# A change to a kernel

A Trainium2 kernel in raw Bass. Each change is traced through the code before it is run; then its result is given, and at the end why.

## The inputs

From the reference program:

~~~python
kernel_name = 'mk_adaln_ffn_d1_seqx_r4_6849df'
_drawn_inputs = setup_inputs
def setup_inputs(seed: int=0):
    np.random.seed(seed)
    _w = jnp.asarray
    def _rec_inputs():
        import jax
        import jax.numpy as jnp
        _rk = jax.random.key(seed)
        x = -7.109e-05 + 0.9999 * jax.random.normal(jax.random.fold_in(_rk, 1), (8, 256, 512), jnp.float32)
        _lenS = 256 - jax.random.randint(jax.random.fold_in(_rk, 7), (8,), 0, max(1, 256 // 4) + 1, jnp.int32)
        _lenS2 = 256 - jax.random.randint(jax.random.fold_in(_rk, 8), (8,), 0, max(1, 256 // 4) + 1, jnp.int32)
        itok_B_0_6 = jax.random.randint(jax.random.fold_in(_rk, 11), (8,), 0, 7, jnp.int32)
        return (x, itok_B_0_6)
    x, itok_B_0_6 = _rec_inputs()
    def _L0_cond_setup():
        import jax, jax.numpy as jnp
        import numpy as np
        B, T, D_IN, D_OUT = (16, 512, 512, 512)
        N_ADAPTERS, RANK = (8, 16)
        key = jax.random.key(seed)
        k_x, k_w, k_a, k_b, k_s, k_idx = jax.random.split(key, 6)
        x = jax.random.normal(k_x, (B, T, D_IN), dtype=jnp.float32)
        W = jax.random.normal(k_w, (D_OUT, D_IN), dtype=jnp.float32) * (1.0 / np.sqrt(D_IN))
        A = jax.random.normal(k_a, (N_ADAPTERS, RANK, D_IN), dtype=jnp.float32) * 0.02
        Bm = jax.random.normal(k_b, (N_ADAPTERS, D_OUT, RANK), dtype=jnp.float32) * 0.02
        scalings = jnp.ones((N_ADAPTERS,), dtype=jnp.float32)
        adapter_idx = jax.random.randint(k_idx, (B,), 0, N_ADAPTERS, dtype=jnp.int32)
        return {'x': x, 'W': W, 'A': A, 'Bm': Bm, 'scalings': scalings, 'adapter_idx': adapter_idx}
    _L0_cond_all = _L0_cond_setup()
    _L0_cond_in = {k: v for k, v in _L0_cond_all.items() if k in ('W', 'A', 'Bm', 'scalings')}
    del _L0_cond_all
    def _L0_ffn_setup():
        import jax, jax.numpy as jnp
        import numpy as np
        B, S, D = (4, 512, 512)
        E, K, M = (8, 2, 256)
        key = jax.random.key(seed)
        k0, k1, k2, k3, k4 = jax.random.split(key, 5)
        d_scale = D ** (-0.5)
        m_scale = M ** (-0.5)
        return {'x': jax.random.normal(k0, (B, S, D), jnp.float32), 'w_gate': jax.random.normal(k1, (D, E), jnp.float32) * d_scale, 'wi_0': jax.random.normal(k2, (E, D, M), jnp.float32) * d_scale, 'wi_1': jax.random.normal(k3, (E, D, M), jnp.float32) * d_scale, 'wo': jax.random.normal(k4, (E, M, D), jnp.float32) * m_scale}
    _L0_ffn_all = _L0_ffn_setup()
    _L0_ffn_in = {k: v for k, v in _L0_ffn_all.items() if k in ('w_gate', 'wi_0', 'wi_1', 'wo')}
    del _L0_ffn_all
    return {'x': x, 'itok_B_0_6': itok_B_0_6, 'L0_cond_W': _L0_cond_in['W'], 'L0_cond_A': _L0_cond_in['A'], 'L0_cond_Bm': _L0_cond_in['Bm'], 'L0_cond_scalings': _L0_cond_in['scalings'], 'L0_ffn_w_gate': _L0_ffn_in['w_gate'], 'L0_ffn_wi_0': _L0_ffn_in['wi_0'], 'L0_ffn_wi_1': _L0_ffn_in['wi_1'], 'L0_ffn_wo': _L0_ffn_in['wo']}
def setup_inputs(seed=0):
    import zlib
    import numpy as np
    out = dict(_drawn_inputs(seed))
    spreads = {'L0_cond_scalings': (1.0, 0.543)}
    factors = {}
    for name, (base, spread) in spreads.items():
        noise = np.random.default_rng([zlib.crc32(name.encode()), seed]).standard_normal(out[name].shape)
        drawn = base * np.exp(spread * noise) if base else spread * noise
        out[name] = jnp.asarray(drawn.astype(out[name].dtype))
    for name, factor in factors.items():
        out[name] = (out[name] * factor).astype(out[name].dtype)
    return out
~~~

## The kernel

This version passes the check below. Parts that the changes do not touch are left out, as marked.

~~~python
import numpy as np
import concourse.bass as bass
from concourse import mybir
from concourse.alu_op_type import AluOpType as ALU
F32, F32R = mybir.dt.float32, mybir.dt.float32r
BF16, I32, U32 = mybir.dt.bfloat16, mybir.dt.int32, mybir.dt.uint32
ACT = mybir.ActivationFunctionType
AX = mybir.AxisListType
P = 128
BATCHES, SEQ, D = 8, 256, 512
TOKENS = BATCHES * SEQ
KD = D // P
ADAPTERS, RANK = 8, 16
EXPERTS, TOP, M = 8, 2, 256
KM = M // P
GROUPS = 3
AROWS = GROUPS * 2 * RANK
ROWS = AROWS + 2 * EXPERTS
THIRD = 2 * RANK
PIECES = KD + KM
PAIRS = PIECES // 2
BLOCKS = TOKENS // P
ENTRIES = BLOCKS * TOP
TILES = TOP * TOKENS // P + EXPERTS - 1
VALUES = 5
Y_RING, Y_SLOTS = 3, 4
B_RING = 3
WARM, FILL = 8, 7
ORDER = (0, 1, 3, 2, 4, 5, 6, 7)
EARLY_PAIRS = 5 * PAIRS
SCRATCH = 4096
FIRST_TILE = [TILES - min(TILES, (min(EXPERTS - e, TOP) * TOKENS + (P - 1) * (EXPERTS - e)) // P) for e in range(EXPERTS)]
FIRST_TILE[EXPERTS - 1] = TILES - BLOCKS
FIRST_TILE[EXPERTS - 2] = TILES - 2 * BLOCKS
C_EXPERT = 0
C_THR = C_EXPERT + EXPERTS
C_TILE = C_THR + BLOCKS
C_BASE = C_TILE + 40
C_SUM = C_BASE + 40
C_BLOCK = C_SUM + BLOCKS * EXPERTS
C_ROW = C_BLOCK + ENTRIES
C_GATE = C_ROW + 1
C_ADAPTER = C_GATE + EXPERTS
C_SAME = C_ADAPTER + 1
C_IOTA = C_SAME + 2 * RANK
C_TILE2 = C_IOTA + 2 * P
C_UPPER = C_TILE2 + 2 * TILES
C_INDEX = C_UPPER + P
C_SCALING = C_INDEX + BATCHES
C_W_GATE = C_SCALING + ADAPTERS
C_ALL = C_W_GATE + KD * EXPERTS
L_IDENT, L_PAD, L_ALL = 0, P, P + 40
def constants(adapter, scalings, w_gate):
    c = np.zeros((P, C_ALL), np.float32)
    c[:, C_EXPERT:C_EXPERT + EXPERTS] = np.arange(EXPERTS)
    c[:, C_THR:C_THR + BLOCKS] = np.arange(BLOCKS) * P
    c[:, C_TILE:C_TILE + 40] = np.arange(40)
    c[:, C_BASE + 1:C_BASE + 40] = 16 + 16 * (np.arange(39) // 2)
# ... lines 59 to 61 left out
    c[AROWS:ROWS, C_GATE:C_GATE + EXPERTS] = np.tile(np.eye(EXPERTS), (2, 1))
# ... lines 63 to 74 left out
def build(nc, xT, x, wT, w, a_all, b_rows, b_all, experts, consts, late_consts, zeros, out):
    y_rows = nc.dram_tensor("y_rows", (TOKENS, D), F32).ap()
    b_parts = nc.dram_tensor("b_parts", (2, ADAPTERS, RANK, D), F32).ap()
    start = nc.sbuf_base + (-nc.sbuf_base) % 64
    def size(shape, dt):
        n = {BF16: 2}.get(dt, 4)
        for s in shape[1:]:
            n *= s
        return n + (-n) % 32
    top = [start]
    def put(name, shape, dt, at=None):
        if at is None:
            at = top[0]
            top[0] += size(shape, dt)
        return nc.alloc_sbuf_tensor_at(name, shape, dt, offset=at)
# ... lines 90 to 95 left out
        at = start + 3 * one_expert + b * 2 * KD * SEQ * 4
# ... lines 97 to 114 left out
    assert top[0] <= start + 3 * one_expert
    top[0] = start + 7 * one_expert
    wt_hi = put("wt_hi", [P, KD, D], F32R)
    wt_raw = put("wt_raw", [P, KD, D], F32, top[0])
    wt_lo = put("wt_lo", [P, KD, D], F32R)
    y_sb = put("y_sb", [P, Y_SLOTS, D], F32)
    assert top[0] <= end_weights
    top[0] = end_weights
    lconst = put("lconst", [P, L_ALL], F32)
    ident, pad_row = lconst[:, L_IDENT:L_IDENT + P], lconst[:, L_PAD:L_PAD + TILES]
    idx_s = put("idx_s", [P, TILES], I32)
    idx_g = put("idx_g", [P, TILES], I32)
    w_tile = put("w_tile", [P, TILES], F32)
    expert_i = put("expert_i", [1, TILES], I32)
    wait_i = put("wait_i", [1, TILES], I32)
    silu_in = put("silu_in", [P, 1], F32)
    shared = top[0]
    yg = put("yg", [P, 2, D], F32)
    yt_hi = put("yt_hi", [P, 2, KD, P], F32R)
    yt_lo = put("yt_lo", [P, 2, KD, P], F32R)
    inter = put("inter", [P, M], F32)
    it_hi = put("it_hi", [P, 2, KM, P], F32R)
    it_lo = put("it_lo", [P, 2, KM, P], F32R)
    scaled = put("scaled", [P, 2, D], F32)
    assert top[0] <= nc.sbuf_usable_end
    top[0] = shared
    sconst = put("sconst", [P, C_ALL], F32)
    a_hl_at = top[0]
    a_hl = put("a_hl", [P, 2, KD, ROWS], F32R)
    b_st = put("b_st", [AROWS, B_RING, D], F32R)
    xl_at = top[0]
# ... lines 146 to 157 left out
    best = put("best", [P, BLOCKS, 8], F32)
    best_at = put("best_at", [P, BLOCKS, 8], U32)
    best_f = put("best_f", [P, BLOCKS, TOP], F32)
    onehot = put("onehot", [P, ENTRIES, EXPERTS], F32)
    chosen = put("chosen", [P, BLOCKS, EXPERTS], BF16)
    gap = put("gap", [P, BLOCKS], F32)
    gap_exp = put("gap_exp", [P, BLOCKS], F32)
    gap_den = put("gap_den", [P, BLOCKS], F32)
    weight = put("weight", [P, BLOCKS, TOP], F32)
    rest = put("rest", [P, ENTRIES], F32)
    rest2 = put("rest2", [P, ENTRIES], F32)
    vals = put("vals", [P, VALUES, ENTRIES], BF16)
    count = put("count", [P, EXPERTS, BLOCKS], F32)
    upto = put("upto", [P, EXPERTS, BLOCKS], F32)
    slot = put("slot", [P, EXPERTS, BLOCKS], F32)
    more = put("more", [P, EXPERTS, BLOCKS], F32)
    n_tiles = put("n_tiles", [P, EXPERTS], F32)
    tile_end = put("tile_end", [P, EXPERTS], F32)
    tile_base = put("tile_base", [P, EXPERTS], F32)
    end_abs = put("end_abs", [P, EXPERTS], F32)
    spare = put("spare", [P, 1], F32)
    one8 = put("one8", [P, EXPERTS], F32)
    picked = put("picked", [P, BLOCKS, TOP, EXPERTS], F32)
    slot_f = put("slot_f", [P, ENTRIES], F32)
    slot_i = put("slot_i", [P, ENTRIES], I32)
    slot_q = put("slot_q", [P, ENTRIES], I32)
    slot_r = put("slot_r", [P, ENTRIES], I32)
    slot_p = put("slot_p", [P, ENTRIES], I32)
    q_16 = put("q_16", [P, ENTRIES], BF16)
    r_16 = put("r_16", [P, ENTRIES], BF16)
    expert_f = put("expert_f", [1, TILES], F32)
    wait_f = put("wait_f", [1, TILES], F32)
    assert top[0] <= nc.sbuf_usable_end, (top[0], nc.sbuf_usable_end)
    cmp_t = put("cmp_t", [1, TILES, EXPERTS - 1], F32, xl_at)
    sums = put("sums", [P, VALUES, TILES], F32, a_hl_at)
    idx_f = put("idx_f", [P, TILES], F32, a_hl_at + 832)
    def const(c, n, rows=P):
        return sconst[0:rows, c:c + n]
    wg = const(C_W_GATE, KD * EXPERTS).rearrange("p (k e) -> p k e", k=KD)
    adapter_b = const(C_INDEX, BATCHES).bitcast(I32)
    scal_b = const(C_SCALING, ADAPTERS, AROWS)
    bank = [nc.alloc_psum_tensor(f"bank{i}", [P, 512], F32) for i in range(8)]
    ps_y = bank[0:Y_RING]
    ps_xa = [bank[3][0:ROWS, 0:SEQ], bank[4][0:ROWS, 0:SEQ]]
    ps_log = [bank[5 + i][:, 0:2 * EXPERTS].rearrange("p (j e) -> p j e", j=2) for i in range(2)]
    ps_g = bank[6][:, 64:64 + EXPERTS]
    ps_gate = bank[6][0:2 * RANK, 128:128 + BATCHES * EXPERTS]
    ps_wg = bank[7][:, 0:KD * EXPERTS]
    ps_rank = bank[7][:, 0:BLOCKS * EXPERTS]
    ps_count = bank[7][:, 256:256 + BLOCKS * EXPERTS]
    ps_list = bank[7][:, 0:VALUES * TILES]
    ps_h, ps_o = [bank[0], bank[1]], [bank[4], bank[5]]
    ps_yt, ps_it = bank[2], bank[3]
    S = nc.alloc_semaphore
    const_in, late_in = S("const_in"), S("late_in")
    w_nat_in, b_nat_in, a_in = S("w_nat_in"), S("b_nat_in"), S("a_in")
    wt_in = [S(f"wt_in{k}") for k in range(KD)]
    x_in = [None] + [S(f"x_in{b}") for b in range(1, BATCHES)]
    x0_in = [S("x0_in0"), S("x0_in1")]
    b_rows_in, b_stored = S("b_rows_in"), S("b_stored")
    b_first_in = [S(f"b_first_in{i}") for i in range(B_RING)]
    b_in = [S(f"b_in{i}") for i in range(B_RING)]
    pair_in = [[S(f"pair_in{e}_{i}") for i in range(PAIRS)] for e in range(EXPERTS)]
    y_stored = [S(f"y_stored{i}") for i in range(Y_SLOTS)]
    out_is_x = S("out_is_x")
    yg_in = [S("yg_in0"), S("yg_in1")]
    added = [S("added0"), S("added1")]
    wait_carried = S("wait_carried")
# ... lines 226 to 233 left out
    y_done, y_copied = S("y_done"), S("y_copied")
# ... lines 235 to 244 left out
    def known(i):
        return isinstance(i, int)
    def ok(i):
        return not known(i) or 0 <= i < TILES
    def steps(engine, body):
        for t in range(-2, T0):
            body(t, t % 2)
        with engine.Fori(T0 // 2, (T1 + 1) // 2) as q:
            body(q * 2, 0)
            body(q * 2 + 1, 1)
        for t in range(T1, TILES + 3):
            body(t, t % 2)
    def landed(t, par):
        return (t - par) * 8 + 16
    def pair(u):
        return ORDER[u // PAIRS], u % PAIRS
    def late_pair(t):
        u = EARLY_PAIRS + t - 1 if known(t) else None
        return u if known(t) and t >= 1 and u < EXPERTS * PAIRS else None
    def x_parts(b):
        return b + 2
    def hi(e, i, n=1):
        if not known(e):
            return weights[:, bass.ds(e, 1), i:i + n].rearrange("p e i n -> p (e i n)")
        return weights[:, e, i:i + n].rearrange("p i n -> p (i n)")
    def lo(e, i, n=1):
        return hi(e, PIECES + i, n)
    def loaded(e, i, n=1):
        return raw[e][:, i:i + n].rearrange("p i n -> p (i n)")
    block = nc.Block()
    with block:
        @block.sync
        def _(sp):
            def load_x(b):
                sp.dma_start(x_raw[b][:], xT[b]).then_inc(x_in[b], 16)
            def load_x0(half):
                k = slice(2 * half, 2 * half + 2)
                sp.dma_start(x_raw[0][:, k], xT[0, :, k]).then_inc(x0_in[half], 16)
            def load_wt(k):
                sp.dma_start(wt_raw[:, k], wT[k]).then_inc(wt_in[k], 16)
            def load_pair(e, i):
                sp.dma_start(loaded(e, 2 * i, 2), experts[i][e]).then_inc(pair_in[e][i], 16)
            def load_expert(e):
                for i in range(PAIRS):
                    load_pair(e, i)
            def store_y(tb):
                sp.wait_ge(y_copied, tb + 1)
                sp.dma_start(y_rows[tb * P:(tb + 1) * P, :], y_sb[:, tb % Y_SLOTS]).then_inc(y_stored[tb % Y_SLOTS], 16)
            def start_out(part):
                rows = slice(part * 2 * P, (part + 1) * 2 * P)
                sp.dma_start(out[rows, :], x[rows, :]).then_inc(out_is_x, 16)
            def load_b(b):
                a = sp.value_load(adapter_b[0:1, b:b + 1], min_val=0, max_val=ADAPTERS - 1)
                for part, rows in enumerate((slice(0, 2 * THIRD), slice(2 * THIRD, AROWS))):
                    n = (rows.stop - rows.start) // RANK
                    sp.dma_start(b_st[rows, b].bitcast(F32), b_parts[part, bass.ds(a, 1)].to_broadcast([n, RANK, D])).then_inc(b_first_in[b], 16)
            load_x0(0)
            load_wt(0)
            load_wt(1)
            load_x0(1)
            load_wt(2)
            load_wt(3)
            load_x(1)
            sp.dma_start(b_raw[:], b_rows).then_inc(b_rows_in, 16)
            sp.dma_start(a_raw[:], a_all).then_inc(a_in, 16)
            sp.dma_start(sconst[:], consts).then_inc(const_in, 16)
            sp.dma_start(w_nat[:], w).then_inc(w_nat_in, 16)
            sp.dma_start(b_nat[:], b_all).then_inc(b_nat_in, 16)
            load_x(2)
            sp.wait_ge(b_lo_done, 1)
            for part in range(2):
                sp.dma_start(b_parts[part].rearrange("a r n -> (a r) n"), b_hl[:, part].bitcast(F32)).then_inc(b_stored, 16)
            load_x(3)
            load_x(4)
            load_x(5)
            sp.wait_ge(const_in, 16)
            sp.wait_ge(b_stored, 32)
            for b in range(B_RING):
                load_b(b)
# ... lines 324 to 335 left out
            store_y(5)
            sp.wait_ge(y_done, 6)
            load_expert(3)
            start_out(3)
# ... lines 340 to 348 left out
            start_out(7)
            sp.wait_ge(list_done, 1)
            load_expert(2)
            sp.wait_ge(y_done, 12)
            load_expert(4)
            for tb in range(12, BLOCKS):
                store_y(tb)
            sp.wait_ge(y_done, BLOCKS)
            sp.wait_ge(xa_done, BATCHES)
            sp.wait_ge(b_stored, 32)
            for i in range(Y_SLOTS):
                sp.wait_ge(y_stored[i], 16 * BLOCKS // Y_SLOTS)
            for u in range(EARLY_PAIRS, EXPERTS * PAIRS):
                sp.wait_ge(t_yt, u - EARLY_PAIRS + 1)
                load_pair(*pair(u))
            for i in range(2):
                sp.wait_ge(added[i], 16 + 16 * len(range(i, TILES, 2)))
        @block.scalar
        def _(act):
            def split_x0(half):
                k = slice(2 * half, 2 * half + 2)
                act.wait_ge(x0_in[half], 16)
                nc.scalar.copy(x_hi[0][:, k], x_raw[0][:, k]).then_inc(x_hi_done, 1)
            def split_wt(k):
                act.wait_ge(wt_in[k], 16)
                nc.scalar.copy(wt_hi[:, k], wt_raw[:, k]).then_inc(wt_hi_done, 1)
            def split_x(b):
                act.wait_ge(x_in[b], 16)
                nc.scalar.copy(x_hi[b][:], x_raw[b][:]).then_inc(x_hi_done, 1)
            def scale_xa(b):
                act.wait_ge(xa_done, b + 1)
                if b >= 2:
                    act.wait_ge(logits_done, b - 1)
                    act.wait_ge(xa_lo_done, b - 1)
                nc.scalar.activation(xl[:, b % 2], ps_xa[b % 2], ACT.Copy, scale=scal[:, b:b + 1]).then_inc(xl_done, 1)
                nc.scalar.activation(xa_st[:, b], ps_xa[b % 2][0:AROWS], ACT.Copy, scale=scal[0:AROWS, b:b + 1]).then_inc(xa_hi_done, 1)
            def split_pair(u):
                e, i = pair(u)
                act.wait_ge(pair_in[e][i], 16)
                nc.scalar.copy(hi(e, 2 * i, 2), loaded(e, 2 * i, 2)).then_inc(w_hi_done, 1)
            def copy_y(tb):
                act.wait_ge(y_done, tb + 1)
                if tb >= Y_SLOTS:
                    act.wait_ge(y_stored[tb % Y_SLOTS], 16 * (tb // Y_SLOTS))
                nc.scalar.copy(y_sb[:, tb % Y_SLOTS], ps_y[tb % Y_RING][:]).then_inc(y_copied, 1)
            split_x0(0)
            split_wt(0)
# ... lines 396 to 399 left out
            split_x(1)
            act.wait_ge(a_in, 16)
            nc.scalar.copy(a_cat[:, :, :, 0, :], a_raw[:]).then_inc(a_hi_done, 1)
            act.wait_ge(b_rows_in, 16)
            nc.scalar.copy(b_hl[:, 0], b_raw[:]).then_inc(b_hi_done, 1)
            split_x(2)
            act.wait_ge(w_gate_done, 1)
            for s in range(2):
                final = nc.scalar.copy(a_hl[:, s, :, AROWS:AROWS + EXPERTS], ps_wg.rearrange("p (k e) -> p k e", k=KD))
            final.then_inc(w_gate_hi, 1)
            split_x(3)
            act.wait_ge(scal_done, 1)
            scale_xa(0)
            scale_xa(1)
# ... lines 414 to 427 left out
            copy_y(5)
            act.wait_ge(gap_done, 1)
            nc.scalar.activation(gap_exp[:], gap[:], ACT.Exp).then_inc(gap_exp_done, 1)
            u = 3
# ... lines 432 to 436 left out
            assert u == EARLY_PAIRS
            act.wait_ge(late_in, 16)
            nc.scalar.activation(silu_in[:], lconst[:, 0:1], ACT.Silu)
            def step(t, par):
                if ok(t - 1):
                    act.wait_ge(t_up, t)
                    if not (known(t) and t - 1 < 1):
                        act.wait_ge(t_it, t - 1)
                    nc.scalar.activation(inter[:], ps_h[(par + 1) % 2][:, 0:M], ACT.Silu).then_inc(t_silu, 1)
                if ok(t + 1):
                    act.wait_ge(t_yt, t + 2)
                    if not (known(t) and t < 1):
                        act.wait_ge(t_up, t)
                    nc.scalar.copy(yt_hi[:, (par + 1) % 2], ps_yt[:].rearrange("p (k n) -> p k n", k=KD)).then_inc(t_yt_hi, 1)
                if ok(t - 2):
                    act.wait_ge(t_down, t - 1)
                    if not (known(t) and t - 2 < 2):
                        act.wait_ge(added[par], (t - par) * 8)
                    i = slice(t - 2, t - 1) if known(t) else bass.ds(t - 2, 1)
                    nc.scalar.activation(scaled[:, par], ps_o[par][:], ACT.Copy, scale=w_tile[:, i]).then_inc(t_scaled, 1)
                if ok(t - 1):
                    act.wait_ge(t_it, t)
                    if not (known(t) and t - 1 < 2):
                        act.wait_ge(t_down, t - 2)
                    nc.scalar.copy(it_hi[:, (par + 1) % 2], ps_it[:, 0:M].rearrange("p (k n) -> p k n", k=KM)).then_inc(t_it_hi, 1)
                if late := late_pair(t):
                    split_pair(late)
            steps(act, step)
        @block.vector
        def _(dve):
            chained = [0]
            def chain(ins):
                chained[0] += 1
                ins.then_inc(dve_chain, 1)
                dve.wait_ge(dve_chain, chained[0])
            V = nc.vector
# ... lines 473 to 475 left out
            def low(out, whole, high):
                return V.tensor_tensor(out, whole, high.bitcast(F32), ALU.subtract)
            def split_x0(half):
                k = slice(2 * half, 2 * half + 2)
                dve.wait_ge(x_hi_done, half + 1)
                low(x_lo[0][:, k], x_raw[0][:, k], x_hi[0][:, k]).then_inc(x_lo_done, 1)
            def split_wt(k):
                dve.wait_ge(wt_hi_done, k + 1)
                low(wt_lo[:, k], wt_raw[:, k], wt_hi[:, k]).then_inc(wt_lo_done, 1)
            def split_x(b):
                dve.wait_ge(x_hi_done, x_parts(b))
                low(x_lo[b][:], x_raw[b][:], x_hi[b][:]).then_inc(x_lo_done, 1)
            def split_pair(u):
                e, i = pair(u)
                dve.wait_ge(w_hi_done, u + 1)
                low(lo(e, 2 * i, 2), loaded(e, 2 * i, 2), hi(e, 2 * i, 2)).then_inc(w_lo_done, 1)
            def split_xa(b):
                dve.wait_ge(xa_hi_done, b + 1)
                rows = slice(THIRD, 2 * THIRD)
                low(xa_st[rows, b], xl[rows, b % 2], xa_st[rows, b]).then_inc(xa_lo_done, 1)
            def choose(b):
                dve.wait_ge(logits_done, b + 1)
                log = ps_log[b % 2]
                V.max(best[:, 2 * b], log[:, 0])
                chain(V.max(best[:, 2 * b + 1], log[:, 1]))
                V.max_index(best_at[:, 2 * b], best[:, 2 * b], log[:, 0])
                V.max_index(best_at[:, 2 * b + 1], best[:, 2 * b + 1], log[:, 1]).then_inc(choice_done, 1)
# ... lines 503 to 521 left out
            chain(V.tensor_tensor(scal_oh[:], scal_oh[:], scal_b.unsqueeze(1).to_broadcast(shape), ALU.mult))
            V.tensor_reduce(scal[0:AROWS], scal_oh[:], AX.X, ALU.add).then_inc(scal_done, 1)
            dve.wait_ge(b_hi_done, 1)
            low(b_hl[:, 1], b_raw[:], b_hl[:, 0]).then_inc(b_lo_done, 1)
# ... lines 526 to 529 left out
            for s in range(2):
                final = low(a_hl[:, s, :, AROWS + EXPERTS:ROWS], ps_wg.rearrange("p (k e) -> p k e", k=KD), a_hl[:, s, :, AROWS:AROWS + EXPERTS])
            final.then_inc(w_gate_lo, 1)
            dve.wait_ge(gate_product, 2)
            V.tensor_copy(gate[0:2 * RANK].rearrange("p b e -> p (b e)"), ps_gate).then_inc(gate_copied, 1)
# ... lines 535 to 542 left out
            split_x(7)
            V.tensor_copy(upper[:], const(C_UPPER, P)).then_inc(setup_done, 1)
            V.tensor_copy(iota2[:], const(C_IOTA, 2 * P))
            V.tensor_copy(tile2[:], const(C_TILE2, 2 * TILES))
# ... lines 547 to 558 left out
            dve.wait_ge(choice_done, BATCHES)
            V.tensor_tensor(gap[:], best[:, :, 1], best[:, :, 0], ALU.subtract).then_inc(gap_done, 1)
            chain(V.tensor_copy(best_f[:], best_at[:, :, 0:TOP]))
            shape = [P, ENTRIES, EXPERTS]
            chain(V.tensor_tensor(onehot[:], best_f[:].rearrange("p t k -> p (t k)").unsqueeze(2).to_broadcast(shape),
                                  const(C_EXPERT, EXPERTS).unsqueeze(1).to_broadcast(shape), ALU.is_equal))
            hot = onehot[:].rearrange("p (t k) e -> p t k e", k=TOP)
            V.tensor_tensor(chosen[:], hot[:, :, 0], hot[:, :, 1], ALU.add).then_inc(chosen_done, 1)
            dve.wait_ge(gap_exp_done, 1)
            chain(V.tensor_scalar(gap_den[:], gap_exp[:], 1.0, None, ALU.add))
            chain(V.reciprocal(weight[:, :, 0], gap_den[:]))
            chain(V.tensor_tensor(weight[:, :, 1], gap_exp[:], weight[:, :, 0], ALU.mult))
            flat = weight[:].rearrange("p t k -> p (t k)")
            chain(V.tensor_copy(vals[:, 2], flat))
            chain(V.tensor_tensor(rest[:], flat, vals[:, 2], ALU.subtract))
            chain(V.tensor_copy(vals[:, 3], rest[:]))
            chain(V.tensor_tensor(rest2[:], rest[:], vals[:, 3], ALU.subtract))
            V.tensor_copy(vals[:, 4], rest2[:])
            dve.wait_ge(rank_done, 1)
            chain(V.tensor_copy(count[:], ps_count.rearrange("p (t e) -> p e t", e=EXPERTS)))
            chain(V.tensor_tensor_scan(upto[:].rearrange("p e t -> p (e t)"), const(C_SUM, BLOCKS * EXPERTS),
                                       count[:].rearrange("p e t -> p (e t)"), 0.0, ALU.mult, ALU.add))
            shape = [P, EXPERTS, BLOCKS]
            chain(V.tensor_tensor(more[:], upto[:, :, BLOCKS - 1:BLOCKS].to_broadcast(shape),
                                  const(C_THR, BLOCKS).unsqueeze(1).to_broadcast(shape), ALU.is_gt))
            V.tensor_tensor(slot[:], upto[:], count[:], ALU.subtract)
            chain(V.tensor_reduce(n_tiles[:], more[:], AX.X, ALU.add))
            chain(V.tensor_tensor_scan(tile_end[:], one8[:], n_tiles[:], 0.0, ALU.mult, ALU.add))
            V.tensor_tensor(tile_base[:], tile_end[:], n_tiles[:], ALU.subtract)
            chain(V.tensor_scalar(spare[:], tile_end[:, EXPERTS - 1:EXPERTS], -1.0, float(TILES), ALU.mult, ALU.add))
            V.tensor_tensor(end_abs[:], tile_end[:], spare[:].to_broadcast([P, EXPERTS]), ALU.add)
            chain(V.tensor_tensor(tile_base[:], tile_base[:], spare[:].to_broadcast([P, EXPERTS]), ALU.add))
            chain(V.tensor_scalar(tile_base[:], tile_base[:], float(P), None, ALU.mult))
            chain(V.tensor_tensor(slot[:], slot[:], tile_base[:].unsqueeze(2).to_broadcast(shape), ALU.add))
            chain(V.tensor_tensor(slot[:], slot[:], ps_rank.rearrange("p (t e) -> p e t", e=EXPERTS), ALU.add))
            for k in range(TOP):
                final = V.tensor_tensor(picked[:, :, k], hot[:, :, k], slot[:].rearrange("p e t -> p t e"), ALU.mult)
            chain(final)
            chain(V.tensor_reduce(slot_f[:], picked[:].rearrange("p t k e -> p (t k) e"), AX.X, ALU.add))
            chain(V.tensor_copy(slot_i[:], slot_f[:]))
            V.tensor_scalar(slot_q[:], slot_i[:], 7, None, ALU.logical_shift_right)
            V.tensor_scalar(slot_r[:], slot_i[:], P - 1, None, ALU.bitwise_and)
            chain(V.tensor_scalar(slot_p[:], slot_i[:], 7, 1, ALU.logical_shift_right, ALU.bitwise_and))
            V.tensor_tensor(vals[:, 0], const(C_BLOCK, ENTRIES), slot_p[:], ALU.subtract)
            V.tensor_copy(q_16[:], slot_q[:])
            V.tensor_copy(r_16[:], slot_r[:])
            chain(V.tensor_tensor(vals[:, 1], const(C_ROW, 1).to_broadcast([P, ENTRIES]), slot_r[:], ALU.subtract))
            def is_slot(out, table, n, at):
                shape = [P, ENTRIES // 2, n, 2]
                return V.tensor_tensor(out, table.rearrange("p (n two) -> p n two", two=2).unsqueeze(1).to_broadcast(shape),
                                       at.rearrange("p (i two) -> p i two", two=2).unsqueeze(2).to_broadcast(shape), ALU.is_equal)
            chain(is_slot(q_eq[:], tile2[:], TILES, q_16[:]))
            shape = [P, ENTRIES // 2, TILES, 2]
            for v in range(VALUES):
                V.tensor_tensor(q_val[:, :, v], q_eq[:], vals[:, v].rearrange("p (i two) -> p i two", two=2).unsqueeze(2).to_broadcast(shape), ALU.mult)
            is_slot(r_eq[:], iota2[:], P, r_16[:]).then_inc(onehots_done, 1)
            shape = [1, TILES, EXPERTS - 1]
            chain(V.tensor_tensor(cmp_t[:], const(C_TILE, TILES, 1).unsqueeze(2).to_broadcast(shape),
                                  end_abs[0:1, 0:EXPERTS - 1].unsqueeze(1).to_broadcast(shape), ALU.is_ge))
            chain(V.tensor_reduce(expert_f[:], cmp_t[:], AX.X, ALU.add))
            V.memset(wait_f[:, 0:1], 0.0)
            chain(V.tensor_tensor(wait_f[:, 1:TILES], expert_f[:, 1:TILES], expert_f[:, 0:TILES - 1], ALU.not_equal))
            chain(V.tensor_scalar(wait_f[:], wait_f[:], 16.0, None, ALU.mult))
            chain(V.tensor_tensor(wait_f[:], wait_f[:], const(C_BASE, TILES, 1), ALU.add))
            V.tensor_copy(wait_i[:], wait_f[:])
            V.tensor_copy(expert_i[:], expert_f[:]).then_inc(tables_done, 1)
            for u in range(2 * PAIRS):
                split_pair(u)
            dve.wait_ge(list_done, 1)
            dve.wait_ge(late_in, 16)
            chain(V.tensor_copy(sums[:].rearrange("p v t -> p (v t)"), ps_list))
            V.tensor_tensor(w_tile[:], sums[:, 2], sums[:, 3], ALU.add)
            chain(V.scalar_tensor_tensor(idx_f[:], sums[:, 0], float(P), sums[:, 1], ALU.mult, ALU.add))
            chain(V.tensor_tensor(idx_f[:], idx_f[:], pad_row, ALU.add))
            V.tensor_tensor(w_tile[:], w_tile[:], sums[:, 4], ALU.add)
            chain(V.tensor_copy(idx_s[:], idx_f[:]))
            V.tensor_scalar(idx_g[:], idx_s[:], TOKENS - 1, None, ALU.bitwise_and).then_inc(tables_done, 1)
            for u in range(2 * PAIRS, EARLY_PAIRS):
                split_pair(u)
            def step(t, par):
                if ok(t - 1):
                    dve.wait_ge(t_silu, t)
                    V.tensor_tensor(inter[:], inter[:], ps_h[(par + 1) % 2][:, M:2 * M], ALU.mult).then_inc(t_inter, 1)
                if ok(t + 1):
                    dve.wait_ge(t_yt_hi, t + 2)
                    s = (par + 1) % 2
                    low(yt_lo[:, s], ps_yt[:].rearrange("p (k n) -> p k n", k=KD), yt_hi[:, s]).then_inc(t_yt_lo, 1)
                if ok(t - 1):
                    dve.wait_ge(t_it_hi, t)
                    s = (par + 1) % 2
                    low(it_lo[:, s], ps_it[:, 0:M].rearrange("p (k n) -> p k n", k=KM), it_hi[:, s]).then_inc(t_it_lo, 1)
                if late := late_pair(t):
                    split_pair(late)
            steps(dve, step)
        @block.gpsimd
        def _(pool):
            def carry_wait():
                pool.sem_inc(wait_carried, 1)
            def adapter_of(b):
                return pool.value_load(adapter_b[0:1, b:b + 1], min_val=0, max_val=ADAPTERS - 1)
            def gather_a(b):
                a = adapter_of(b)
                if b >= 2:
                    pool.wait_ge(xa_done, b - 1)
                shape = [P, KD, GROUPS, 2 * RANK]
                picked_a = a_cat[:, :, bass.ds(a, 1)].rearrange("p k a c r -> p k a (c r)").to_broadcast(shape)
                nc.gpsimd.tensor_copy(a_hl[:, b % 2, :, 0:AROWS].rearrange("p k (g c) -> p k g c", g=GROUPS), picked_a.bitcast(F32)).then_inc(a_ready, 1)
            def load_b(b):
                a = adapter_of(b)
                pool.wait_ge(y_done, 2 * (b - B_RING + 1))
                for part, rows in enumerate((slice(0, 2 * THIRD), slice(2 * THIRD, AROWS))):
                    n = (rows.stop - rows.start) // RANK
                    pool.dma_start(b_st[rows, b % B_RING].bitcast(F32), b_parts[part, bass.ds(a, 1)].to_broadcast([n, RANK, D])).then_inc(b_in[b % B_RING], 16)
            pool.wait_ge(const_in, 16)
            pool.wait_ge(a_lo_done, 1)
            for b in range(BATCHES):
                gather_a(b)
            pool.dma_start(lconst[:], late_consts).then_inc(late_in, 16)
            for i in range(2):
                pool.dma_start(out[TOKENS + i * P:TOKENS + (i + 1) * P], zeros[i * P:(i + 1) * P]).then_inc(added[i], 16)
            pool.wait_ge(b_stored, 32)
            for b in range(B_RING, BATCHES):
                load_b(b)
            for i in range(Y_SLOTS):
                pool.wait_ge(y_stored[i], 16 * BLOCKS // Y_SLOTS)
            pool.wait_ge(tables_done, 2)
            def gather(t):
                s = t % 2
                if t >= 2:
                    pool.wait_ge(t_yt, t - 1)
                carry_wait()
                pool.indirect_dma_start(yg[:, s], None, y_rows, bass.IndirectOffsetOnAxis(idx_g[:, t:t + 1], 0)).then_inc(yg_in[s], 16)
            def scatter(t):
                s = t % 2
                pool.wait_ge(t_scaled, t + 1)
                if t == 0:
                    pool.wait_ge(out_is_x, 16 * BLOCKS // 2)
                pool.wait_ge(added[s], 16 + 16 * (t // 2))
                if t >= 1:
                    before = pool.value_load(wait_i[0:1, t:t + 1], min_val=16, max_val=16 * TILES)
                    pool.wait_ge(added[1 - s], before)
                carry_wait()
                pool.indirect_dma_start(out, bass.IndirectOffsetOnAxis(idx_s[:, t:t + 1], 0), scaled[:, s], None,
                                        compute_op=ALU.add).then_inc(added[s], 16)
            gather(0)
            gather(1)
# ... lines 705 to 710 left out
        def _(pe):
            mm = nc.tensor.matmul
            def first_product(b):
                pe.wait_ge(x_lo_done, x_parts(b))
                pe.wait_ge(a_ready, b + 1)
                if b >= 2:
                    pe.wait_ge(xa_hi_done, b - 1)
                for k in range(KD):
                    mm(ps_xa[b % 2], a_hl[:, b % 2, k], x_hi[b][:, k], start=(k == 0), stop=False)
                    final = mm(ps_xa[b % 2], a_hl[:, b % 2, k], x_lo[b][:, k], start=False, stop=(k == KD - 1))
                final.then_inc(xa_done, 1)
            def base(b, j, chunks=range(KD), passes=(0, 1, 2)):
                tb = 2 * b + j
                if b > 0 and chunks[0] == 0:
                    pe.wait_ge(x_lo_done, x_parts(b))
                    if tb >= Y_RING:
                        pe.wait_ge(y_copied, tb - Y_RING + 1)
                cols = slice(j * P, (j + 1) * P)
                for k in chunks:
                    for n in passes:
                        mm(ps_y[tb % Y_RING][:], (x_lo if n == 2 else x_hi)[b][:, k, cols], (wt_lo if n == 1 else wt_hi)[:, k],
                           start=(k == 0 and n == 0), stop=False)
            def base0_high(k):
                pe.wait_ge(x_hi_done, k // 2 + 1)
                pe.wait_ge(wt_hi_done, k + 1)
                base(0, 0, (k,), (0,))
                base(0, 1, (k,), (0,))
            def base0_low(k):
                pe.wait_ge(x_lo_done, k // 2 + 1)
                pe.wait_ge(wt_lo_done, k + 1)
                base(0, 0, (k,), (1, 2))
                base(0, 1, (k,), (1, 2))
            def delta(b, j):
                if j == 0:
                    pe.wait_ge(xa_lo_done, b + 1)
                    if b < B_RING:
                        pe.wait_ge(b_first_in[b], 32)
                    else:
                        pe.wait_ge(b_in[b % B_RING], 32 * (b // B_RING))
                mm(ps_y[(2 * b + j) % Y_RING][:], xa_st[:, b, j * P:(j + 1) * P], b_st[:, b % B_RING], start=False, stop=True).then_inc(y_done, 1)
            def logits(b):
                pe.wait_ge(xl_done, b + 1)
                if b >= 2:
                    pe.wait_ge(choice_done, b - 1)
                for j in range(2):
                    final = mm(ps_log[b % 2][:, j], xl[:, b % 2, j * P:(j + 1) * P], gate[:, b], start=True, stop=True)
                final.then_inc(logits_done, 1)
            def gate_chunk(c):
                for k in range(KD):
                    final = mm(ps_wg[:, c * EXPERTS:(c + 1) * EXPERTS], w_nat[:, k, c * P:(c + 1) * P], wg[:, k],
                               start=(k == 0), stop=(k == KD - 1))
                if c == KD - 1:
                    final.then_inc(w_gate_done, 1)
            pe.wait_ge(ones_done, 1)
            for _ in range(WARM):
# ... lines 766 to 784 left out
            for k in range(KD):
                final = mm(ps_g, b_nat[:, k], wg[:, k], start=(k == 0), stop=(k == KD - 1))
            final.then_inc(gate_product, 1)
            base(1, 0, (3,))
            pe.wait_ge(gate_copied, 1)
            for b in range(BATCHES):
                final = mm(ps_gate[:, b * EXPERTS:(b + 1) * EXPERTS], select[:, b], g_all[:], start=True, stop=True)
            final.then_inc(gate_product, 1)
            pe.wait_ge(w_gate_lo, 1)
            first_product(0)
# ... lines 795 to 821 left out
            all_chosen = chosen[:].rearrange("p t e -> p (t e)")
            mm(ps_rank, upper[:], all_chosen, start=True, stop=True)
            mm(ps_count, ones[:], all_chosen, start=True, stop=True).then_inc(rank_done, 1)
            base(3, 0)
            base(3, 1)
            delta(3, 0)
            delta(3, 1)
            for b in range(4, BATCHES):
                base(b, 0)
                base(b, 1)
                if b == 5:
                    pe.wait_ge(onehots_done, 1)
                    for i in range(ENTRIES):
                        final = mm(ps_list, r_eq[:, i // 2, :, i % 2], q_val[:, i // 2, :, :, i % 2].rearrange("p v t -> p (v t)"), start=(i == 0), stop=(i == ENTRIES - 1))
                    final.then_inc(list_done, 1)
                delta(b, 0)
                delta(b, 1)
            def split(e):
                pe.wait_ge(w_lo_done, PAIRS * (ORDER.index(e) + 1))
            for _ in range(FILL):
                for k in range(KD):
                    mm(bank[6][:], wt_hi[:, k, 0:P], wt_hi[:, k], start=True, stop=True)
            pe.wait_ge(tables_done, 1)
            pe.wait_ge(late_in, 16)
            def expert_of(t):
                i = slice(t, t + 1) if known(t) else bass.ds(t, 1)
                return pe.value_load(expert_i[0:1, i], min_val=0, max_val=EXPERTS - 1)
            def step(t, par):
                if ok(t):
                    if known(t):
                        for e in range(EXPERTS):
                            if min(FIRST_TILE[e], T0 - 1) == t:
                                split(e)
                    e_up = expert_of(t)
                if ok(t - 2):
                    e_down = expert_of(t - 2)
                    pe.wait_ge(t_it_lo, t - 1)
                    if not (known(t) and t - 2 < 2):
                        pe.wait_ge(t_scaled, t - 3)
                    for k in range(KM):
                        mm(ps_o[par][:], it_hi[:, par, k], hi(e_down, KD + k), start=(k == 0), stop=False)
                        mm(ps_o[par][:], it_lo[:, par, k], hi(e_down, KD + k), start=False, stop=False)
                        final = mm(ps_o[par][:], it_hi[:, par, k], lo(e_down, KD + k), start=False, stop=(k == KM - 1))
                    final.then_inc(t_down, 1)
                if ok(t + 1):
                    s = (par + 1) % 2
# ... lines 868 to 870 left out
                    for k in range(KD):
                        final = nc.tensor.transpose(ps_yt[:, k * P:(k + 1) * P], yg[:, s, k * P:(k + 1) * P], ident)
                    final.then_inc(t_yt, 1)
                if ok(t - 1):
                    pe.wait_ge(t_inter, t)
                    if not (known(t) and t - 1 < 1):
                        pe.wait_ge(t_it_lo, t - 1)
                    for k in range(KM):
                        final = nc.tensor.transpose(ps_it[:, k * P:(k + 1) * P], inter[:, k * P:(k + 1) * P], ident)
                    final.then_inc(t_it, 1)
                if ok(t):
                    pe.wait_ge(t_yt_lo, t + 1)
                    if not (known(t) and t < 2):
                        pe.wait_ge(t_inter, t - 1)
                    for k in range(KD):
                        mm(ps_h[par][:], yt_hi[:, par, k], hi(e_up, k), start=(k == 0), stop=False)
                        mm(ps_h[par][:], yt_lo[:, par, k], hi(e_up, k), start=False, stop=False)
                        final = mm(ps_h[par][:], yt_hi[:, par, k], lo(e_up, k), start=False, stop=(k == KD - 1))
                    final.then_inc(t_up, 1)
            steps(pe, step)
def kernel(**inputs):
# ... lines 892 to 913 left out
    for name, v in arrays.items():
        v = np.ascontiguousarray(v)
        given[f"in_{name}"] = v
        aps[name] = nc.dram_tensor(f"in_{name}", v.shape, mybir.dt.from_np(v.dtype), kind="ExternalInput").ap()
    out = nc.dram_tensor("out_0", (TOKENS + 2 * P, D), F32, kind="ExternalOutput").ap()
# ... lines 919 to 922 left out
~~~

## The check

Each version is built for the chip and then run in the instruction-level simulator with its race detector on. The run must end, and the outputs must be finite and agree with the reference within bounds. A version can fail by a data race, a semaphore race, a deadlock, NaN or inf, wrong values, a read of memory that it has not written, or a refusal by the build. The simulator fills memory that was never written with NaN and refuses most reads of bytes that still belong to an earlier tile.

## Change 1, to the kernel above

~~~diff
--- before.py
+++ after.py
@@ -25,7 +25,8 @@
 VALUES = 5
 Y_RING, Y_SLOTS = 3, 4
 B_RING = 3
-WARM, FILL = 8, 7
+WARM = 8
+EARLY_TILES = 4
 ORDER = (0, 1, 3, 2, 4, 5, 6, 7)
 EARLY_PAIRS = 5 * PAIRS
 SCRATCH = 4096
@@ -127,6 +128,7 @@
     w_tile = put("w_tile", [P, TILES], F32)
     expert_i = put("expert_i", [1, TILES], I32)
     wait_i = put("wait_i", [1, TILES], I32)
+    need_i = put("need_i", [1, EARLY_TILES * Y_SLOTS], I32)
     silu_in = put("silu_in", [P, 1], F32)
     shared = top[0]
     yg = put("yg", [P, 2, D], F32)
@@ -170,6 +172,10 @@
     count = put("count", [P, EXPERTS, BLOCKS], F32)
     upto = put("upto", [P, EXPERTS, BLOCKS], F32)
     slot = put("slot", [P, EXPERTS, BLOCKS], F32)
+    place = put("place", [P, EXPERTS, BLOCKS], F32)
+    need = put("need", [1, EARLY_TILES], F32)
+    need_of = put("need_of", [1, EARLY_TILES, Y_SLOTS], F32)
+    need_at = put("need_at", [1, EARLY_TILES, Y_SLOTS], I32)
     more = put("more", [P, EXPERTS, BLOCKS], F32)
     n_tiles = put("n_tiles", [P, EXPERTS], F32)
     tile_end = put("tile_end", [P, EXPERTS], F32)
@@ -189,6 +195,7 @@
     wait_f = put("wait_f", [1, TILES], F32)
     assert top[0] <= nc.sbuf_usable_end, (top[0], nc.sbuf_usable_end)
     cmp_t = put("cmp_t", [1, TILES, EXPERTS - 1], F32, xl_at)
+    cmp_n = put("cmp_n", [1, EARLY_TILES, EXPERTS * BLOCKS], F32, a_hl_at + 1536)
     sums = put("sums", [P, VALUES, TILES], F32, a_hl_at)
     idx_f = put("idx_f", [P, TILES], F32, a_hl_at + 832)
     def const(c, n, rows=P):
@@ -590,9 +597,9 @@
             chain(V.tensor_tensor(tile_base[:], tile_base[:], spare[:].to_broadcast([P, EXPERTS]), ALU.add))
             chain(V.tensor_scalar(tile_base[:], tile_base[:], float(P), None, ALU.mult))
             chain(V.tensor_tensor(slot[:], slot[:], tile_base[:].unsqueeze(2).to_broadcast(shape), ALU.add))
-            chain(V.tensor_tensor(slot[:], slot[:], ps_rank.rearrange("p (t e) -> p e t", e=EXPERTS), ALU.add))
+            chain(V.tensor_tensor(place[:], slot[:], ps_rank.rearrange("p (t e) -> p e t", e=EXPERTS), ALU.add))
             for k in range(TOP):
-                final = V.tensor_tensor(picked[:, :, k], hot[:, :, k], slot[:].rearrange("p e t -> p t e"), ALU.mult)
+                final = V.tensor_tensor(picked[:, :, k], hot[:, :, k], place[:].rearrange("p e t -> p t e"), ALU.mult)
             chain(final)
             chain(V.tensor_reduce(slot_f[:], picked[:].rearrange("p t k e -> p (t k) e"), AX.X, ALU.add))
             chain(V.tensor_copy(slot_i[:], slot_f[:]))
@@ -621,6 +628,17 @@
             chain(V.tensor_scalar(wait_f[:], wait_f[:], 16.0, None, ALU.mult))
             chain(V.tensor_tensor(wait_f[:], wait_f[:], const(C_BASE, TILES, 1), ALU.add))
             V.tensor_copy(wait_i[:], wait_f[:])
+            shape = [1, EARLY_TILES, EXPERTS * BLOCKS]
+            chain(V.tensor_tensor(cmp_n[:], const(C_THR + 1, EARLY_TILES, 1).unsqueeze(2).to_broadcast(shape),
+                                  slot[0:1].rearrange("p e t -> p (e t)").unsqueeze(1).to_broadcast(shape), ALU.is_gt))
+            chain(V.tensor_reduce(need[:], cmp_n[:], AX.X, ALU.add))
+            chain(V.scalar_tensor_tensor(need[:], expert_f[:, 0:EARLY_TILES], -float(BLOCKS), need[:], ALU.mult, ALU.add))
+            chain(V.tensor_scalar(need[:], need[:], float(Y_SLOTS), float(Y_SLOTS - 1), ALU.max, ALU.add))
+            shape = [1, EARLY_TILES, Y_SLOTS]
+            chain(V.tensor_tensor(need_of[:], need[:].unsqueeze(2).to_broadcast(shape),
+                                  const(C_EXPERT, Y_SLOTS, 1).unsqueeze(1).to_broadcast(shape), ALU.subtract))
+            chain(V.tensor_copy(need_at[:], need_of[:]))
+            V.tensor_scalar(need_i[:], need_at[:].rearrange("p t s -> p (t s)"), 2, 4, ALU.logical_shift_right, ALU.logical_shift_left)
             V.tensor_copy(expert_i[:], expert_f[:]).then_inc(tables_done, 1)
             for u in range(2 * PAIRS):
                 split_pair(u)
@@ -679,13 +697,20 @@
             pool.wait_ge(b_stored, 32)
             for b in range(B_RING, BATCHES):
                 load_b(b)
-            for i in range(Y_SLOTS):
-                pool.wait_ge(y_stored[i], 16 * BLOCKS // Y_SLOTS)
             pool.wait_ge(tables_done, 2)
             def gather(t):
                 s = t % 2
                 if t >= 2:
                     pool.wait_ge(t_yt, t - 1)
+                if t < EARLY_TILES:
+                    at = t * Y_SLOTS
+                    needed = [pool.value_load(need_i[0:1, at + i:at + i + 1], min_val=16, max_val=16 * BLOCKS // Y_SLOTS) for i in range(Y_SLOTS)]
+                    for i in range(Y_SLOTS):
+                        pool.wait_ge(y_stored[i], needed[i])
+                        carry_wait()
+                elif t == EARLY_TILES:
+                    for i in range(Y_SLOTS):
+                        pool.wait_ge(y_stored[i], 16 * BLOCKS // Y_SLOTS)
                 carry_wait()
                 pool.indirect_dma_start(yg[:, s], None, y_rows, bass.IndirectOffsetOnAxis(idx_g[:, t:t + 1], 0)).then_inc(yg_in[s], 16)
             def scatter(t):
@@ -838,9 +863,6 @@
                 delta(b, 1)
             def split(e):
                 pe.wait_ge(w_lo_done, PAIRS * (ORDER.index(e) + 1))
-            for _ in range(FILL):
-                for k in range(KD):
-                    mm(bank[6][:], wt_hi[:, k, 0:P], wt_hi[:, k], start=True, stop=True)
             pe.wait_ge(tables_done, 1)
             pe.wait_ge(late_in, 16)
             def expert_of(t):
~~~

### Trace

1. The diff, in order.
 - Constants: `FILL` goes, `EARLY_TILES = 4` comes.
 - SBUF: `need_i` [1,16] I32 (64 bytes) goes before `shared`; `place` (512 bytes), `need`, `need_of`, `need_at` (32 + 64 + 64) join the routing buffers; `cmp_n` is laid at `a_hl_at + 1536`.
 - DVE: the rank sum goes to `place`, `picked` reads `place`, `slot` keeps block starts; seven instructions make `need_i` before `tables_done` 1.
 - Pool: the four full `y_stored` waits before the gathers go; gathers 0 to 3 wait on register values, gather 4 on 64 each.
 - PE: 28 matmuls into `bank[6]` go.

2. Is the block count right? Before the rank is added, `slot[e, b]` is the first position of block b in expert e, `upto - count + tile_base`. `const(C_THR + 1, EARLY_TILES, 1)` holds 128, 256, 384, 512. For tile t, `cmp_n` counts starts below (t+1)*128. Experts finished by tile t contribute 16 each, removed by `-float(BLOCKS)` times `expert_f`. Later experts start at or beyond (t+1)*128 and fail the strict test. Starts rise with b, so the remainder n is a prefix of blocks that includes every token of the tile. That is sufficient.

3. Does the shift arithmetic match the stores? n is raised to at least 4, then 3 - i is added, shifted right 2 and left 4. n=4 gives 7,6,5,4, all 1, so 16. n=6 gives 9,8,7,6, so 32,32,16,16: blocks 0..5 put two stores on slots 0 and 1. n=16 gives 19..16, so 64. The bounds 16 and 64 hold. Unused rows: `idx_s` must lie within the 2304 rows of `out`, so pads at 2048 and up mask to rows 0 to 255, blocks 0 and 1, covered by the floor of 4. The `pad_row` values are left out.

4. Can two stores fill one `y_stored` wait? Store tb+4 needs `y_copied` tb+5, and `copy_y(tb + 4)` waits for `16 * (tb // Y_SLOTS)` rounds on the same slot. Stores on one semaphore are therefore serial, which meets the warning in the Trainium skill's "DMA: Bandwidth & Descriptors" about two DMAs sharing a semaphore. No ambiguity.

5. `cmp_n`: 4*128*4 = 2048 bytes at 1536, ending at 3584. `a_hl` is 2*4*112*4 = 3584, so it ends exactly there. It overwrites both `a_hl` halves, read by `first_product(6)` and `(7)`. DVE has passed `choose(7)`: `logits_done` 8 follows `xl_done` 8, which follows `xa_done` 8. Those reads are over. `sums` (780 bytes) and `idx_f` (832 to 988) lie below 1536. Each `need` step is chained; `need_i` precedes the `expert_i` copy that increments `tables_done`, and pool waits for 2. Operands are SBUF on partition 0, and the two shifts act on I32. Space totals cannot be formed with allocations left out; growth is 736 bytes.

6. Does an earlier gather overwrite live SBUF? `sconst` is 816 floats, 3264 bytes; `yg` is 4096, so it covers `sconst` and 832 bytes of `a_hl`, which `sums` reuses. DVE has read `sums` before `tables_done` 2, and pool waits for that. Pool's own `adapter_b` loads precede it. `b_st` lies above `yg` and `xa_st` below it, so the PE deltas still running are not hit. Closed.

7. DRAM: gather t reads `y_rows` while blocks beyond the prefix are being stored. The rows differ by step 2. Scatters of neighbouring tiles of one expert already overlap inside `out` by distinct rows, since `wait_i` only demands the previous tile where the expert changes. The same granularity serves here.

8. What else did the removed waits hold? `ps_y = bank[0:Y_RING]` is banks 0, 1, 2, and `ps_yt, ps_it = bank[2], bank[3]`. Block 14 uses bank 14 % 3 = 2. Act reads it in `copy_y(14)` after `y_done` 15. PE then transposes tile 0 into `ps_yt`, bank 2, at step t=-1. What orders that write after the Act read?
 Before the change: `yg_in` for tile 0 followed gather(0), which followed `y_stored` 64 on all slots, each store following `y_copied`. So `copy_y(14)` and `copy_y(15)` were finished.

9. After the change, gather(0) waits for `tables_done` 2 and a prefix. If tile 0 is one of the spare leading tiles, `need` is 0, raised to 4: blocks 0 to 3. If it is a real first tile with about 32 tokens per block for an expert, the prefix is a handful of blocks. Neither reaches block 14. `tables_done` 2 needs `list_done` (PE at b=5) and `w_hi_done` 6, not the last y copy; the interleaving on Act is partly left out, but with 15 early splits the sixth is not the tail. So `yg_in[0]` may reach 16 while PE is still in batches 6 or 7.

10. PE's tail: `base(7, 0)` waits `y_copied` 14-3+1 = 12, `base(7, 1)` waits 13. Block 14 needs `y_copied` 15 for safety; no printed PE wait asks that. Then come `delta(7, 0)` with `y_done` 15, `delta(7, 1)`, `tables_done` 1 (long met), `late_in` (long met), step -2 with nothing, and step -1 with the transposes into bank 2. Three lines before the transposes (868 to 870) are left out. The diff leaves them alone, and in the earlier version the y stores covered this bank through the gather; nothing printed shows a wait on `y_copied` there. `split` does not run, since `ok(-1)` is false.

11. Timing: `delta(7, 1)` is one matmul after `y_done` 15, while Act's copy reads 512 columns from PSUM and has the larger fixed cost. The 28 filler matmuls that stood in between are gone too. PE therefore writes bank 2, all quadrants, while Act reads it. The PSUM page of the Trainium skill counts a TensorE write and a ScalarE read in one bank and quadrant at once as a collision.

12. Other banks: `ps_h` bank 0 is first written after `t_yt_lo` 1, which follows Act's `yt_hi` copy, behind `copy_y(15)` in Act's order. Bank 3 held `ps_xa`, finished. No deadlock: y stores need nothing from the gathers.

13. The early-count arithmetic holds, but the removed waits also protected bank 2 between Act's copy of block 14 and PE's first transpose. That pair is now unordered by any printed line, before any result is used. The forecast is a data race in PSUM; the remaining doubt is the three hidden lines.

Verdict before the run: it fails with a data race (chance of passing: 17 in 100).

### Result

The version failed with a data race.

~~~text
PsumBankConflict: PSUM bank conflict (core 0): PE WRITE(bank2) and the earlier Activation READ(bank2) both use PSUM bank 2, partitions 0-31, and nothing orders them: the earlier instruction is Activation instruction #62 and engine PE is only synchronized with Activation instructions through #57.
Prior Instruction I-474 : ACT TensorCopy wait:S[y_stored2]>=48 out=[dt.float32@y_sb_95_set+1024:[[2048, 128], [1, 512]]] in=[dt.float32@bank2_set:[[512, 128], [1, 512]]]  update:S[y_copied]++1
Current Instruction I-2788 :  PE Matmult wait:S[yg_in0]>=16 out=[dt.float32@bank2_set:[[512, 128], [1, 128]]] in=[dt.float32@lconst_96_set:[[168, 128], [1, 128]], dt.float32@yg_104_set:[[1024, 128], [1, 128]]] start_tensor_calc=True stop_tensor_calc=True is_transpose=True tile_size=(128, 128) tile_position=(0, 0) 
~~~

## Trying a fix

Steps 8 to 11 found this fault. I-474 is `copy_y(14)`: its wait `S[y_stored2]>=48` fits 14 % 4 and 16 * 3. I-2788 is a first transpose into `ps_yt`, held only by `yg_in0` at 16. PE needs a wait on `y_copied` there.

~~~diff
--- before.py
+++ after.py
@@ -866,4 +866,5 @@
             pe.wait_ge(tables_done, 1)
             pe.wait_ge(late_in, 16)
+            pe.wait_ge(y_copied, BLOCKS)
             def expert_of(t):
                 i = slice(t, t + 1) if known(t) else bass.ds(t, 1)
~~~

`y_copied` at 16 means Act has finished reading `ps_y` for every block, so banks 0, 1 and 2 are free before PE reuses them. The last copies need only `y_done` and stores that no gather holds up, so no cycle forms, and the early gathers stay. The remaining risk is a hidden second fault: the dynamic gather reads of `y_rows` beside later stores. They look sound from the printed lines. Chance of passing: 85 in 100.

The patched version passed the check.

The pass confirms that PE's wait on `y_copied` closes the race; the patched version was not run on a chip. The transpose needs 15, so `BLOCKS` adds one copy: block 15 lies in bank 0, which `ps_h` reaches only behind Act's own order. Given up is that overlap; the early gathers stay. "held only by `yg_in0`" is too narrow: `tables_done` and `late_in` precede it. "need only `y_done` and stores" omits Act's earlier instructions.

## Why change 1 failed

The rule is that of the message and of the Trainium skill's page "PSUM — Partial Sum Buffer": a TensorE write and a ScalarE read of one bank and quadrant need an order between them, whatever the data flow. Before the change, the four full `y_stored` waits ahead of gather 0 gave it.

A chip would be harmed if the two overlap: the page measures that pair as `PSUM_COLLISION`, and colliding reads mostly get wrong data.

The trace in hindsight. The forecast was right, by the real cause. Steps 8 to 11 decided it and hold. Step 9's "the sixth is not the tail" leaned on left-out Activation lines, and step 10 left three PE lines open; the message settles the doubt about order for this pair. Step 4 writes the count with the code's own `tb`: for `copy_y(tb + 4)` it is `16 * (tb // Y_SLOTS + 1)`, and with that count its conclusion stands. Step 7's order of gather and later stores in `y_rows` was not settled by the failure, since the run stopped at bank 2; the patched version, which keeps those gathers and stores, passed with the race detector on.

To carry over. When a wait is removed or narrowed so that a next phase starts earlier, list every PSUM bank that both phases use, and find for each the order, by waits (also on a later compute instruction of the same engine), by an explicit drain, or, between two matmuls or transposes of one row tile, through TensorE's own queue, that still puts the old phase's last access before the new phase's first access.
